# A change to a kernel

A Trainium2 kernel in raw Bass. Each change is traced through the code before it is run; then its result is given, and at the end why.

## The inputs

From the reference program:

~~~python
kernel_name = 'mk_prb_d1_jaxref_r8_b3a478'
_drawn_inputs = setup_inputs
def setup_inputs(seed: int=0):
    np.random.seed(seed)
    _w = jnp.asarray
    def _L0_attn_setup():
        import jax, jax.numpy as jnp
        import numpy as np
        B, N, D_MODEL, H, D_HEAD = (1, 256, 128, 16, 64)
        A0, A1, LIM = (1.0, 1.0, 1.0)
        def _fastmax_causal_p1(q, k, v):
            qn = jnp.max(jnp.linalg.norm(q, axis=-1), axis=-1)[..., None, None]
            kn = jnp.max(jnp.linalg.norm(k, axis=-1), axis=-1)[..., None, None]
            q = LIM * q / qn
            k = LIM * k / kn
            n = q.shape[2]
            kv = jnp.cumsum(k[..., :, None] * v[..., None, :], axis=2)
            num = A0 * jnp.cumsum(v, axis=2) + A1 * jnp.einsum('bhnd,bhnde->bhne', q, kv)
            ksum = jnp.cumsum(k, axis=2)
            den = A0 * jnp.arange(1, n + 1, dtype=q.dtype) + A1 * jnp.einsum('bhnd,bhnd->bhn', q, ksum)
            return num / den[..., None]
        key = jax.random.key(seed)
        ks = jax.random.split(key, 6)
        s = 1.0 / np.sqrt(D_MODEL).astype(np.float32)
        return {'X': jax.random.normal(ks[0], (B, N, D_MODEL), jnp.float32), 'Wq': jax.random.normal(ks[1], (H * D_HEAD, D_MODEL), jnp.float32) * s, 'Wk': jax.random.normal(ks[2], (H * D_HEAD, D_MODEL), jnp.float32) * s, 'Wv': jax.random.normal(ks[3], (H * D_HEAD, D_MODEL), jnp.float32) * s, 'Wo': jax.random.normal(ks[4], (D_MODEL, H * D_HEAD), jnp.float32) * s, 'bo': jnp.zeros((D_MODEL,), jnp.float32)}
    _L0_attn_in = _L0_attn_setup()
    def _L0_ffn_setup():
        import jax, jax.numpy as jnp
        import numpy as np
        NUM_EXPERTS = 8
        TOP_K = 2
        B, T, D, F = (4, 256, 128, 352)
        key = jax.random.key(seed)
        ks = jax.random.split(key, 5)
        return {'x': jax.random.normal(ks[0], (B, T, D), dtype=jnp.float32), 'router_w': jax.random.normal(ks[1], (D, NUM_EXPERTS), dtype=jnp.float32) * 0.02, 'gate_proj': jax.random.normal(ks[2], (NUM_EXPERTS, D, F), dtype=jnp.float32) * 0.02, 'up_proj': jax.random.normal(ks[3], (NUM_EXPERTS, D, F), dtype=jnp.float32) * 0.02, 'down_proj': jax.random.normal(ks[4], (NUM_EXPERTS, F, D), dtype=jnp.float32) * 0.02}
    _L0_ffn_in = _L0_ffn_setup()
    _d = {'L0_attn_X': _L0_attn_in['X'], 'L0_attn_Wq': _L0_attn_in['Wq'], 'L0_attn_Wk': _L0_attn_in['Wk'], 'L0_attn_Wv': _L0_attn_in['Wv'], 'L0_attn_Wo': _L0_attn_in['Wo'], 'L0_attn_bo': _L0_attn_in['bo'], 'L0_ffn_router_w': _L0_ffn_in['router_w'], 'L0_ffn_gate_proj': _L0_ffn_in['gate_proj'], 'L0_ffn_up_proj': _L0_ffn_in['up_proj'], 'L0_ffn_down_proj': _L0_ffn_in['down_proj']}
    _x0 = _d['L0_attn_X']
    _d['L0_attn_X'] = jax.random.normal(jax.random.fold_in(jax.random.key(seed), 1), (8, 1024, 128), dtype=_x0.dtype)
    del _x0
    return _d
def setup_inputs(seed=0):
    import zlib
    import numpy as np
    out = dict(_drawn_inputs(seed))
    spreads = {'L0_attn_bo': (0.0, 0.42)}
    factors = {'L0_ffn_router_w': 8.0,
     'L0_ffn_gate_proj': 8.0,
     'L0_ffn_up_proj': 8.0,
     'L0_ffn_down_proj': 8.0,
     'L0_attn_Wq': 8.0,
     'L0_attn_Wk': 8.0}
    for name, (base, spread) in spreads.items():
        noise = np.random.default_rng([zlib.crc32(name.encode()), seed]).standard_normal(out[name].shape)
        drawn = base * np.exp(spread * noise) if base else spread * noise
        out[name] = jnp.asarray(drawn.astype(out[name].dtype))
    for name, factor in factors.items():
        out[name] = (out[name] * factor).astype(out[name].dtype)
    return out
~~~

## The kernel

This version passes the check below. Parts that the changes do not touch are left out, as marked.

~~~python
import numpy as np
import concourse.bass as bass
from concourse import mybir
from contextlib import ExitStack
B, N, D = 8, 1024, 128
H, DH = 16, 64
E, F = 8, 352
P = 128
C = B * N // P
CB = N // P
HP = H // 2
NCP = CB // 2
SUB = 2 * CB
V1 = DH + 1
K2 = 2
TILES = K2 * C + E
# ... lines 17 to 21 left out
SPARE = E + TAIL
RT = 8
# ... lines 24 to 26 left out
XR = 2 * CB
NB = 8
EPS = 1e-5
def build(nc, x, wkq, wv, wo, bo, rw, gate_up_w, down_head, down_tail, out):
# ... lines 31 to 34 left out
    ys_d = nc.dram_tensor("expert_rows", (K2 * B * N + SPARE * P, D), f32, kind="Internal").ap()
    ctx = ExitStack()
    with ctx:
        at = [nc.sbuf_base]
        def place(name, shape, dt=f32, size=4):
            n = size
            for d in shape[1:]:
                n *= d
            t = nc.alloc_sbuf_tensor_at(name, shape, dt, offset=at[0])
            at[0] += -(-n // 32) * 32
            return t
        at[0] = -(-at[0] // 32) * 32
# ... lines 47 to 50 left out
        causal = place("causal", [P, DH])
        before, ones = place("before", [P, P], bf16, 2), place("ones", [P, P], bf16, 2)
        nsel, psel = place("nsel", [P, 32]), place("psel", [P, P])
        fmask, floor = place("fmask", [P, 4]), place("floor", [P, 1])
        negf = place("negf", [P, 2])
# ... lines 56 to 61 left out
        iop, dump = place("iop", [P, 1]), place("dump", [P, RT], i32)
# ... lines 63 to 73 left out
        m1, m2, mm, wtop = place("m1", [P, CB]), place("m2", [P, CB]), place("mm", [P, CB]), place("wtop", [P, K2, CB])
# ... lines 75 to 77 left out
        xsr = place("xsr", [P, 4, SUB])
        mx = place("mx", [P, NCP, 2, 2])
        mxa, ra, rb, rc = (place(n, [P, 2, 2]) for n in ("mxa", "ra", "rb", "rc"))
        cq, R = place("cq", [P, 2]), place("R", [P, 4, 2])
        cvec = place("cvec", [P, HP])
        cntf = place("cntf", [P, 2])
        VC = place("VC", [P, 2, HP, V1], bf16, 2)
        sel = place("sel", [P, SUB, DH], bf16, 2)
        over_w = at[0]
        Wh, Wl = place("Wh", [P, 2 * H * DH], f32r), place("Wl", [P, 2 * H * DH], f32r)
# ... lines 88 to 94 stand in the diff
        ks = place("ks", [P, NCP, HP, 2 * P])
        qs = place("qs", [P, NCP, HP, 2 * P])
        over_v = at[0]
        vaug = place("vaug", [P, 2, 2, HP, V1])
        A_at = at[0]
        A = place("A", [P, 2, 2, HP, DH])
        kn = place("kn", [P, 2, HP, DH])
        st_at = at[0]
        st = place("st", [P, 4, HP, V1])
        num_at = at[0]
        num = place("num", [P, HP, 2, DH])
        numT = place("numT", [P, HP, P])
        yv = place("yv", [P, HP, DH])
        rden = place("rden", [P, 2, 2, 4])
        end_att = at[0]
        at[0] = over_w
        gu = place("gu", [P, E, 2, F])
        assert at[0] <= over_x
        at[0] = over_x
        dn = place("dn", [P, FT, E, D])
        xt = place("xt", [P, RT, ROW])
        xtTh, xtTl = place("xtTh", [P, 2, P], f32r), place("xtTl", [P, 2, P], f32r)
        wd = place("wd", [P, RT, 2])
        wdi = place("wdi", [P, RT], i32)
        sl = place("sl", [P, 2, F])
        act_ = place("act_", [P, 2, FT * P])
        aT = place("aT", [P, 2, FT, P])
        yt = place("yt", [P, RT, D])
        assert at[0] <= shared, (at[0], shared)
# ... lines 124 to 130 stand in the diff
        assert at[0] <= num_at
        at[0] = shared
        guh = place("guh", [P, E, 2, F], f32r)
        at[0] = shared
        ge = place("ge", [P, TILES + 2, E])
        iot = place("iot", [P, TILES + 2])
        tef = place("tef", [P, TILES + 2])
        rowf = place("rowf", [P, TILES + 2])
        assert at[0] <= shared + 4 * 2 * P * HP * 2
        at[0] = shared + 4 * 2 * P * HP * NCP
        gul = place("gul", [P, E, 2, F], f32r)
        at[0] = shared + 4 * 2 * P * HP * NCP
        blank2 = place("blank2", [P, E, ROW])
        at[0] = shared
        er = place("er", [P, OB, K2, CB, D])
        ot = place("ot", [P, OB, CB, D])
        end4 = at[0]
        assert max(end_att, end4) <= nc.sbuf_usable_end, (end_att, end4, nc.sbuf_usable_end)
        bank = [ctx.enter_context(nc.psum_tensor(f"bank{n}", [P, 512], f32)) for n in range(NB)]
# ... lines 150 to 155 left out
        x_in, w_in = [sem(f"x_in{n}") for n in range(B)], [sem(f"w_in{n}") for n in range(5)]
        s_pool, s_const, s_late = sem("s_pool"), sem("s_const"), sem("s_late")
        s_chain, s_bs, s_stat, s_sqrt, s_rs = sem("s_chain"), sem("s_bs"), sem("s_stat"), sem("s_sqrt"), sem("s_rs")
        s_wh, s_wl, s_wrl, s_wvh, s_wvl = sem("s_wh"), sem("s_wl"), sem("s_wrl"), sem("s_wvh"), sem("s_wvl")
        z_tail, z_out = sem("z_tail"), sem("z_out")
        n_xn = sem("n_xn")
        a_x, a_l, a_f, a_n, a_vc, a_c, a_r, a_KT, a_S, a_D, a_I, a_N, a_V, a_T, a_O = (
            sem(f"a_{n}") for n in ("x", "l", "f", "n", "vc", "c", "r", "KT", "S", "D", "I", "N", "V", "T", "O"))
        e_xh, e_xs, e_L, e_f, e_sq, e_mx, e_xsr, e_vcf, e_vc, e_R, e_c, e_rk, e_kn, e_A, e_st, e_rd, e_num, e_v, e_nT, e_y = (
            sem(f"e_{n}") for n in ("xh", "xs", "L", "f", "sq", "mx", "xsr", "vcf", "vc", "R", "c", "rk", "kn", "A", "st",
                                    "rd", "num", "v", "nT", "y"))
        e_n1 = sem("e_n1")
        s_mx, s_croot, s_mm, s_exp, s_rows = sem("s_mx"), sem("s_croot"), sem("s_mm"), sem("s_exp"), sem("s_rows")
# ... lines 169 to 174 left out
        f_xt, f_sc = [sem(f"f_xt{n}") for n in range(RT)], [sem(f"f_sc{n}") for n in range(RT)]
# ... lines 176 to 182 left out
            return n * (c + AHEAD) + k + 1
        def start_ahead(eng, *pairs, spare=0):
            for s, n in pairs:
                eng.sem_inc(s, n * AHEAD - spare)
# ... lines 187 to 196 stand in the diff
            return [("l", G)]
        def uses_fills(G, qk):
            return [("f", G, 4 * qk + g) for g in range(4)]
# ... lines 200 to 207 left out
        def uses_D(g):
            return [("D", g, t, hg) for hg in range(2) for t in range(1 if g % CB == CB - 1 else 2)]
# ... lines 210 to 213 left out
        def psum_order():
            for j in range(2):
                yield from uses_x(j)
            for j in range(NCP):
                yield from uses_fills(j, 0)
# ... lines 219 to 229 stand in the diff
            yield from uses_KT(0)
            yield ("C", 0)
            yield from uses_S(0)
            yield from uses_D(0)
            yield from uses_KT(1)
            for g in range(C):
                b, c = g // CB, g % CB
                G, more = NCP * (b + 1) + c // 2, b < B - 1
# ... lines 238 to 282 left out
        def pbank(*job):
            return bank[AT[job] % NB]
# ... lines 285 to 356 left out
        def _(pool):
            start_ahead(pool, (o_a, 1), (f_wi, 1))
            for t in o_out:
                pool.sem_inc(t, 16)
            pool.memset(ident[:], 0.0).then_inc(s_pool, 1)
            pool.wait_ge(s_pool, 1)
            pool.affine_select(out=ident[:], in_=ident[:], compare_op=ALU.not_equal, fill=1.0,
                               base=0, pattern=[[-1, P]], channel_multiplier=1).then_inc(s_const, 1)
# ... lines 365 to 372 left out
            pool.affine_select(out=tri[:], in_=tri[:], compare_op=ALU.is_ge, fill=0.0,
                               base=0, pattern=[[1, P]], channel_multiplier=-1).then_inc(s_late, 1)
            pool.affine_select(out=before[:], in_=before[:], compare_op=ALU.is_gt, fill=0.0,
                               base=0, pattern=[[1, P]], channel_multiplier=-1).then_inc(s_late, 1)
            pool.iota(ord8[:], pattern=[[-1, E]], base=E, channel_multiplier=0,
                      allow_small_or_imprecise_dtypes=True).then_inc(s_late, 1)
            pool.iota(run[:], pattern=[[CAP, E]], base=0, channel_multiplier=0,
                      allow_small_or_imprecise_dtypes=True).then_inc(s_late, 1)
            pool.iota(iop[:], pattern=[[0, 1]], base=0, channel_multiplier=1,
                      allow_small_or_imprecise_dtypes=True).then_inc(s_late, 1)
            pool.iota(cntf[:, 0:1], pattern=[[0, 1]], base=0, channel_multiplier=DH,
                      allow_small_or_imprecise_dtypes=True).then_inc(s_late, 1)
            pool.iota(meta[:].rearrange("p (b c) k m -> p b c k m", b=B)[:, :, :, :, 0],
                      pattern=[[N, B], [1, CB], [B * N, K2]], base=0, channel_multiplier=CB,
                      allow_small_or_imprecise_dtypes=True).then_inc(s_late, 1)
            pool.memset(first[:, :, 0:1], 0.0).then_inc(s_late, 1)
            pool.iota(dump[:], pattern=[[P, RT]], base=K2 * B * N, channel_multiplier=1).then_inc(s_late, 1)
            pool.wait_ge(s_late, 9)
            for g in range(4):
                pool.affine_select(out=psel[:], in_=psel[:], compare_op=ALU.not_equal, fill=1.0, base=-32 * g,
                                   pattern=[[-1, 2], [0, DH]], channel_multiplier=1).then_inc(s_late, 1)
                pool.wait_ge(s_late, 10 + g)
            for n in range(6):
                pool.affine_select(out=sel[:], in_=sel[:], compare_op=ALU.not_equal, fill=1.0,
# ... lines 397 to 410 stand in the diff
            def scatter(g, k):
                pool.indirect_dma_start(xs_d, bass.IndirectOffsetOnAxis(ap=slot[:, g % XR, k:k + 1], axis=0),
                                        xn[:, g % XR, :], None).then_inc(c_out[k][g % 2], 16)
# ... lines 414 to 419 left out
            for b in range(B):
# ... lines 421 to 423 left out
                if b == B - 1:
                    pool.wait_ge(a_N, 2 * (b * CB + 1) + 2)
# ... lines 426 to 429 left out
                    pool.iota(iot[:], pattern=[[1, TILES + 2]], base=0, channel_multiplier=0,
                              allow_small_or_imprecise_dtypes=True).then_inc(s_blank, 1)
                    pool.wait_ge(s_blank, 5)
                    pool.wait_ge(r_pad, 1)
                    for e in range(E):
                        pool.indirect_dma_start(xs_d, bass.IndirectOffsetOnAxis(ap=pad[:, e:e + 1], axis=0),
# ... lines 436 to 442 stand in the diff
                        second(g - 1)
                second(b * CB + CB - 1)
            pool.wait_ge(a_V, 2 * C)
# ... lines 446 to 449 left out
            pool.memset(act_[:], 0.0).then_inc(f_ms, 1)
            pool.memset(wd[:], 0.0).then_inc(f_ms, 1)
            pool.memset(aT[:], 0.0).then_inc(f_ms, 1)
# ... lines 453 to 459 stand in the diff
                    pool.wait_ge(f_wi, ev(1, i))
                    pool.wait_ge(f_yt, ev(1, i))
                    pool.sem_inc(s_pass, 1)
# ... lines 463 to 469 stand in the diff
                    pool.wait_ge(o_in[s], 16 * K2 * (b4 + 1))
                    pool.tensor_tensor(er[:, s, 0], er[:, s, 0], er[:, s, 1], ALU.add).then_inc(o_a, 1)
        @block.scalar
        def _(act):
# ... lines 474 to 478 left out
            def normalise(g):
# ... lines 480 to 483 left out
                act.activation(xn[:, g % XR, 0:D], xa[:, g, :], ACT.Identity,
                               scale=rstd[:, g % XR:g % XR + 1], bias=nmr[:, g % XR:g % XR + 1]).then_inc(n_xn, 1)
            def x_hi(G):
                act.wait_ge(a_x, G + 1)
                act.activation(xTh[:, G % NCP].rearrange("p c i -> p (c i)"), pbank("x", G)[:, 0:2 * P], ACT.Copy).then_inc(e_xh, 1)
# ... lines 489 to 496 left out
            def keys_out(g):
                act.wait_ge(a_KT, g + 1)
                for par in range(2):
                    act.activation(kn[:, par].rearrange("p h e -> p (h e)"), pbank("KT", g, par)[:], ACT.Copy).then_inc(e_kn, 1)
            def values_out(g):
                for par in range(2):
                    act.wait_ge(a_V, 2 * g + par + 1)
                    act.activation(vaug[:, g % 2, par, :, 0:DH], pbank("V", g, par)[:].rearrange("p (h e) -> p h e", e=DH),
                                   ACT.Copy).then_inc(e_v, 1)
            def heads_out(g):
                for h in range(2):
                    act.wait_ge(a_T, 2 * g + h + 1)
                    act.activation(numT[:, 4 * h:4 * h + 4, :].rearrange("p h i -> p (h i)"), pbank("T", g, h)[:],
                                   ACT.Copy).then_inc(e_nT, 1)
            def scale_q(b, c):
                act.wait_ge(e_c, b + 1)
                for p in range(4 if c == 0 else 0, HP):
                    q_ = qs[:, c // 2, p, P * (c % 2):P * (c % 2) + P]
                    last = act.activation(q_, q_, ACT.Copy, scale=cvec[:, p:p + 1])
                last.then_inc(e_q, 1)
            def scale_root(b):
# ... lines 518 to 536 stand in the diff
            for n in range(2):
                act.activation(Wvh[:, 512 * n:512 * n + 512], wvraw[:, 512 * n:512 * n + 512], ACT.Copy).then_inc(s_wvh, 1)
            for j in range(NCP):
                for f in range(4):
                    square(j, f)
                if j < 2:
                    x_hi(j + 2)
# ... lines 544 to 557 left out
            for g in range(C):
# ... lines 559 to 582 left out
                if c == rank_at(b):
                    act.wait_ge(s_mm, b + 1)
                    act.activation(mm[:], mm[:], ACT.Exp).then_inc(s_exp, 1)
# ... lines 586 to 600 left out
                if b == B - 1 and c >= 6:
                    if c == 6:
                        act.wait_ge(f_w, 16)
                        act.wait_ge(a_N, 2 * (g - 1) + 2)
                        act.wait_ge(f_te, 1)
                    for e in range(4 * (c - 6), 4 * (c - 6) + 4):
                        act.activation(guh[:, e], gu[:, e], ACT.Copy).then_inc(f_wh, 1)
            heads_out(C - 1)
            act.preload_act_table(ACT.Silu)
            def tile_hi(i, s):
                act.wait_ge(f_xT, ev(1, i))
                act.wait_ge(f_u, ev(1, i - 2))
                act.activation(xtTh[:, s, :], bank[0][:, 0:P], ACT.Copy).then_inc(f_xTh, 1)
            def result(i, r, s, uses):
                act.wait_ge(f_y, ev(1, i))
                act.wait_ge(f_sc[r], 16 * uses)
                act.activation(yt[:, r, :], bank[6 + s][:, 0:D], ACT.Copy, scale=wd[:, r, 1:2]).then_inc(f_yt, 1)
            tile_hi(0, 0)
            with act.Fori(0, TILES // RT) as i4:
                for r in range(RT):
                    i, s = i4 * RT + r, r % 2
                    tile_hi(i + 1, 1 - s)
# ... lines 623 to 629 stand in the diff
            with act.Fori(0, B // OB) as b4:
                for s in range(OB):
                    b = b4 * OB + s
                    act.wait_ge(o_b, ev(1, b))
                    act.dma_start(out[bass.ds(b, 1)].rearrange("a p c d -> p (a c) d"), ot[:, s]).then_inc(o_out[s], 16)
        @block.vector
        def _(dve):
            start_ahead(dve, (f_xTl, 1), (f_wd, 1), (f_act, 1), (o_b, 1))
            start_ahead(dve, (f_aTc, 1), spare=1)
            links = [0]
            def link(ins):
                links[0] += 1
                ins.then_inc(s_chain, 1)
                dve.wait_ge(s_chain, links[0])
            def rsqrt(dst, val, root, tmp):
                link(dve.reciprocal(dst, root))
                link(dve.tensor_tensor(tmp, dst, dst, ALU.mult))
                link(dve.tensor_tensor(tmp, tmp, val, ALU.mult))
# ... lines 648 to 653 left out
            def batch_stats(b):
                dve.wait_ge(s_bs, CB * (b + 1))
                for c in range(CB):
                    links[0] += 1
                    dve.bn_aggr(mv[:, c, :], bns[:, c, :]).then_inc(s_chain, 1)
                dve.wait_ge(s_chain, links[0])
                dve.tensor_scalar(tv[:], mv[:, :, 1], EPS, None, ALU.add).then_inc(s_stat, 1)
            def batch_scale(b):
# ... lines 662 to 664 left out
                dve.scalar_tensor_tensor(nmr[:, cs], mv[:, :, 0], -1.0, rstd[:, cs], ALU.mult, ALU.mult).then_inc(s_rs, 1)
            def weights_lo(n):
                o = slice(512 * n, 512 * n + 512)
                dve.wait_ge(s_wh, n + 1)
                dve.tensor_tensor(Wl[:, o], wraw[:, o], Wh[:, o], ALU.subtract).then_inc(s_wl, 1)
            def x_lo(G):
# ... lines 671 to 675 left out
                dve.tensor_reduce(xs[:, 4 * j:4 * j + 4], src[:, 0:2 * P].rearrange("p (s i) -> p s i", i=DH),
                                  AX.X, ALU.add).then_inc(e_xs, 1)
# ... lines 678 to 686 left out
            def norm_max(G, qk):
                dve.wait_ge(a_n, 2 * G + qk + 1)
                dve.tensor_reduce(mx[:, G % NCP, qk, :], pbank("n", G, qk)[:].rearrange("p (l i) -> p l i", l=2),
                                  AX.X, ALU.max).then_inc(e_mx, 1)
            def values_before(b):
                dve.wait_ge(e_xs, NCP * (b + 1))
                link(dve.tensor_tensor_scan(pre[:, 1:SUB + 1], onesf[:], xs[:], 0.0, ALU.mult, ALU.add))
                dve.tensor_copy(xsr[:, 0:3, :], pre[:, 0:SUB].unsqueeze(1).broadcast_to([P, 3, SUB])).then_inc(e_xsr, 1)
            def values_parts(b):
                dve.wait_ge(a_vc, b + 1)
                src = pbank("VC", b)[:].rearrange("p (h e) -> p h e", e=DH)
                part = VC[:, b % 2, :, 0:DH]
                yf, sf = yv[:].rearrange("p h e -> p (h e)"), pbank("VC", b)[:]
                link(dve.tensor_copy(part, src))
                links[0] += 1
                dve.scalar_tensor_tensor(yv[:], part, negf[:, 0:1], src, ALU.mult, ALU.add).then_inc(s_chain, 1)
                dve.wait_ge(s_chain, links[0])
                dve.sem_inc(e_vcf, 1)
                link(dve.tensor_copy(part, yv[:]))
                link(dve.scalar_tensor_tensor(yv[:], part, negf[:, 1:2], yv[:], ALU.mult, ALU.add))
                dve.tensor_copy(part, yv[:]).then_inc(e_vc, 1)
            def scale_of(b):
                dve.wait_ge(e_mx, 2 * NCP * (b + 1))
# ... lines 710 to 714 left out
                dve.tensor_tensor(R[:], cq[:].unsqueeze(1).broadcast_to([P, 4, 2]),
                                  fmask[:].unsqueeze(2).broadcast_to([P, 4, 2]), ALU.mult).then_inc(e_R, 1)
            def scale_out(b):
# ... lines 718 to 720 left out
                dve.tensor_copy(cvec[:], pbank("C", b)[:, 0:HP]).then_inc(e_c, 1)
                dve.wait_ge(e_c, b + 1)
                q_ = qs[:, 0, 0:4, 0:P]
                dve.tensor_tensor(q_, q_, cvec[:, 0:4].unsqueeze(2).broadcast_to([P, 4, P]), ALU.mult).then_inc(e_q0, 1)
            def mask(g):
                dve.wait_ge(a_S, g + 1)
                for par in range(2):
                    dve.scalar_tensor_tensor(A[:, g % 2, par], pbank("S", g, par)[:].rearrange("p (h i) -> p h i", i=DH), 1.0,
                                             causal[:].unsqueeze(1).broadcast_to([P, HP, DH]), ALU.add, ALU.mult).then_inc(e_A, 1)
            def heads(g):
                for hg in range(2):
                    dve.wait_ge(a_N, 2 * g + hg + 1)
# ... lines 733 to 735 left out
                    for par in range(2):
                        v = pbank("N", g, hg, par)[:, 0:4 * V1].rearrange("p (h e) -> p h e", e=V1)
                        dve.wait_ge(e_rd, 4 * g + 2 * hg + par + 1)
                        if par == 0:
                            dve.tensor_tensor(num[:, 4 * hg:4 * hg + 4, 0, :], v[:, :, 0:DH],
                                              rden[:, hg, 0].unsqueeze(2).broadcast_to([P, 4, DH]), ALU.mult).then_inc(e_num, 1)
                            continue
                        for t in range(2):
                            last = dve.tensor_tensor(num[halves(t), 4 * hg:4 * hg + 4, 1, :], v[halves(1 - t), :, 0:DH],
                                                     rden[halves(1 - t), hg, 1].unsqueeze(2).broadcast_to([DH, 4, DH]), ALU.mult)
                            last.then_inc(e_num if t == 1 else e_n1, 1)
            def state(g):
                b, c = g // CB, g % CB
                for t in range(1 if c == CB - 1 else 2):
                    for hg in range(2):
                        s, hs = 2 * c + t, slice(4 * hg, 4 * hg + 4)
                        dve.wait_ge(a_D, 2 * g + hg + 1)
                        d = pbank("D", g, t, hg)[:, 0:4 * V1]
# ... lines 754 to 761 stand in the diff
                                dve.wait_ge(e_st, st_no(b, c, 0, hg))
                            dve.tensor_tensor(new, d, st[:, s % 4, hs, :].rearrange("p h e -> p (h e)"), ALU.add).then_inc(e_st, 1)
            def attended(g):
                dve.wait_ge(a_O, g + 1)
                dve.tensor_tensor(xa[:, g, :], pbank("O", g)[:, 0:D], xa[:, g, :], ALU.add).then_inc(e_y, 1)
            def add_bias(b):
                if b == 0:
                    dve.wait_ge(w_in[4], 32)
                dve.wait_ge(n_xn, CB * (b + 1))
                xb = xa[:, b * CB:(b + 1) * CB, :]
                link(dve.tensor_tensor(xb, xb, bob[:].unsqueeze(1).broadcast_to([P, CB, D]), ALU.add))
            bc = [P, CB, E]
            full = [P, TILES + 2, E]
            def first_of(best, src, k):
                link(dve.tensor_tensor(eqw[:], src, best[:].unsqueeze(2).broadcast_to(bc), ALU.is_equal))
                link(dve.tensor_tensor(eqw[:], eqw[:], ord8[:].unsqueeze(1).broadcast_to(bc), ALU.mult))
# ... lines 778 to 784 stand in the diff
                Lb = L[:, b % 2]
                link(dve.tensor_reduce(m1[:], Lb, AX.X, ALU.max))
                first_of(m1, Lb, 0)
                link(dve.scalar_tensor_tensor(L2[:].rearrange("p c e -> p (c e)"),
# ... lines 789 to 795 stand in the diff
                dve.tensor_copy(rowsum[:], rowf32[:]).then_inc(s_rows, 1)
                link(dve.tensor_tensor_scan(incl[:].rearrange("p e c -> p (e c)"), first[:].rearrange("p e c -> p (e c)"),
                                            ohs[:].rearrange("p e c -> p (e c)"), 0.0, ALU.mult, ALU.add))
                link(dve.tensor_tensor(incl[:], incl[:], ohs[:], ALU.subtract))
            def place_rows(b):
                dve.wait_ge(a_r, b + 1)
                cs = slice(b * CB, (b + 1) * CB)
                src = pbank("R", b)
                link(dve.tensor_tensor(t8[:], src[:, 0:E], run[:], ALU.add))
                dve.tensor_tensor(run[:], src[:, E:2 * E], run[:], ALU.add).then_inc(e_rk, 1)
                link(dve.tensor_tensor(incl[:], incl[:], t8[:].unsqueeze(2).broadcast_to([P, E, CB]), ALU.add))
                for k in range(K2):
                    links[0] += 1
                    dve.tensor_tensor(posn[:, k], oh[:, k], incl[:].rearrange("p e c -> p c e"), ALU.mult).then_inc(s_chain, 1)
                dve.wait_ge(s_chain, links[0])
                link(dve.tensor_reduce(slf[:], posn[:], AX.X, ALU.add))
# ... lines 812 to 817 left out
            def pads_of():
                dve.wait_ge(e_rk, B)
                links[0] += 1
                dve.memset(tile_e[:], 0).then_inc(s_chain, 1)
# ... lines 822 to 834 left out
            def rows_of():
# ... lines 836 to 840 left out
                dve.tensor_copy(tile_e[:, 2:TILES + 2], tef[:, 0:TILES]).then_inc(f_te, 1)
            for t, v in ((nsel, 0.0), (fmask, 0.0), (floor, 1.0), (negf, -1.0)):
                links[0] += 1
                dve.memset(t[:], v).then_inc(s_chain, 1)
            dve.wait_ge(s_chain, links[0])
            dve.memset(nsel[0:DH, 0:1], 1.0).then_inc(s_const, 1)
            dve.memset(nsel[DH:P, 1:2], 1.0).then_inc(s_const, 1)
            for g in range(4):
                dve.memset(fmask[32 * g:32 * g + 32, g:g + 1], 1.0).then_inc(s_const, 1)
                dve.memset(floor[32 * g:32 * g + 2, :], 0.0).then_inc(s_const, 1)
            for n in range(2):
                dve.memset(negf[DH * n:DH * n + 16, 0:1], 0.0).then_inc(s_const, 1)
                dve.memset(negf[DH * n:DH * n + 32, 1:2], 0.0).then_inc(s_const, 1)
# ... lines 854 to 861 left out
            dve.wait_ge(s_wh, 5)
            dve.tensor_tensor(rwl[:], rwf[:], rwh[:], ALU.subtract).then_inc(s_wrl, 1)
            weights_lo(2)
            weights_lo(3)
            for j in range(NCP):
                for f in range(4):
                    copy_fill(j, f)
                if j == 0:
                    for n in range(2):
                        o = slice(512 * n, 512 * n + 512)
                        dve.wait_ge(s_wvh, n + 1)
                        dve.tensor_tensor(Wvl[:, o], wvraw[:, o], Wvh[:, o], ALU.subtract).then_inc(s_wvl, 1)
# ... lines 874 to 879 stand in the diff
                    for c in range(CB, 2 * CB):
                        chunk_stats(c)
                    batch_stats(1)
                for f in range(4, 8):
# ... lines 884 to 907 stand in the diff
            mask(0)
            state(0)
            for g in range(C):
                b, c = g // CB, g % CB
                G, more = NCP * (b + 1) + c // 2, b < B - 1
                if c == 0 and g > 0:
# ... lines 914 to 922 stand in the diff
                    scale_out(b + 1)
                    state(g + 1)
                    mask(g + 1)
# ... lines 926 to 928 left out
                if c == 5 and more:
                    x_lo(G + 1)
                    values_before(b + 1)
                if c > 0:
                    attended(g - 1)
                if g + 1 < C:
                    state(g + 1)
# ... lines 936 to 942 stand in the diff
                    mask(g + 2)
                if c == rank_at(b):
                    place_rows(b)
# ... lines 946 to 954 left out
                if more:
                    if c > 0:
                        norm_max(G - 1 + c % 2, 1 - c % 2)
                    for f in range(4):
                        copy_fill(G, 4 * (c % 2) + f)
# ... lines 960 to 966 stand in the diff
                    dve.wait_ge(s_blank, 5)
                    tiles_of()
                if b == B - 1 and c == 4:
# ... lines 970 to 972 left out
                if b == B - 1 and c >= 6:
                    for e in range(4 * (c - 6), 4 * (c - 6) + 4):
                        dve.wait_ge(f_wh, e + 1)
                        dve.tensor_tensor(gul[:, e], gu[:, e], guh[:, e], ALU.subtract).then_inc(f_wl, 1)
            attended(C - 1)
            def tile_lo(i, s):
                dve.wait_ge(f_xTh, ev(1, i))
                dve.tensor_tensor(xtTl[:, s, :], bank[0][:, 0:P], xtTh[:, s, :], ALU.subtract).then_inc(f_xTl, 1)
            def tile_meta(i, r):
                dve.wait_ge(f_wi, ev(1, i - RT))
                dve.wait_ge(f_yt, ev(1, i - RT))
                dve.tensor_copy(wd[:, r, :], xt[:, r, D:D + 2]).then_inc(f_wd, 1)
# ... lines 985 to 991 left out
            with dve.Fori(0, TILES // RT) as i4:
                for r in range(RT):
# ... lines 994 to 1000 left out
                    dve.tensor_tensor(act_[:, s, 0:F], bank[3 + s][:, 0:F], sl[:, s, :], ALU.mult).then_inc(f_act, 1)
            hidden_out(TILES - 1, 1)
            barrier(dve, 1)
            with dve.Fori(0, B // OB) as b4:
                for s in range(OB):
# ... lines 1006 to 1008 left out
                    dve.tensor_tensor(ot[:, s], er[:, s, 0], xa[:, bass.ds(b * CB, CB), :], ALU.add).then_inc(o_b, 1)
        @block.tensor
        def _(pe):
# ... lines 1012 to 1018 left out
            def transpose_x(G):
                wait_bank(pe, "x", G)
                pe.wait_ge(n_xn, 2 * G + 2)
                for i in range(2):
                    last = pe.transpose(pbank("x", G)[:, P * i:P * i + P], xn[:, (2 * G + i) % XR, 0:D], ident[:])
                last.then_inc(a_x, 1)
            def fill(G, f):
# ... lines 1026 to 1031 left out
                for i in range(2):
                    w = slice(P * (2 * f + i), P * (2 * f + i) + P)
                    last = split3(pbank("f", G, f)[:, 2 * P * i:2 * P * i + 2 * P].rearrange("p (c i) -> p c i", c=2),
                                  Wh[:, w], Wl[:, w], xTh[:, j], xTl[:, j])
                last.then_inc(a_f, 1)
            def logits(G):
# ... lines 1038 to 1041 left out
                for i in range(2):
                    last = split3(pbank("l", G)[:, E * i:E * i + E], xTh[:, j, i], xTl[:, j, i], rwh[:], rwl[:])
                last.then_inc(a_l, 1)
            def norms(G, qk):
                wait_bank(pe, "n", G, qk)
                pe.wait_ge(e_sq, 8 * G + 4 * qk + 4)
                for g in range(4):
                    last = pe.matmul(pbank("n", G, qk)[32 * g:32 * g + 32, :], nsel[:], sq[:, g], start=True, stop=True,
                                     tile_position=(0, 32 * g))
                last.then_inc(a_n, 1)
            def values(g):
                j, i = g // 2 % NCP, g % 2
                for par in range(2):
                    wait_bank(pe, "V", g, par)
                    if g == 0:
                        pe.wait_ge(s_wvl, par + 1)
                    w = slice(512 * par, 512 * par + 512)
# ... lines 1059 to 1070 stand in the diff
                pe.wait_ge(e_R, b + 1)
                if b == 0:
                    pe.wait_ge(s_late, 19)
                pe.matmul(pbank("C", b)[:, 0:HP], psel[:], R[:].rearrange("p g l -> p (g l)"), start=True, stop=True).then_inc(a_c, 1)
            def rank(b):
                wait_bank(pe, "R", b)
                pe.wait_ge(s_rows, b + 1)
                pe.matmul(pbank("R", b)[:, 0:E], before[:], rowsum[:], start=True, stop=True)
                pe.matmul(pbank("R", b)[:, E:2 * E], ones[:], rowsum[:], start=True, stop=True).then_inc(a_r, 1)
            def tokens(g, t):
                o = P * (g % 2) + DH * t
                return g // 2 % NCP, slice(o, o + DH)
            def keys(g):
# ... lines 1084 to 1086 left out
                j, w = g // 2 % NCP, slice(P * (g % 2), P * (g % 2) + P)
                for p in range(HP):
                    for par in range(2):
                        last = pe.transpose(pbank("KT", g, par)[:, DH * p:DH * p + DH], ks[halves(par), j, p, w],
                                            ident[halves(par), halves(par)], tile_position=(DH * par, 0))
                last.then_inc(a_KT, 1)
            def scores(g):
# ... lines 1094 to 1098 left out
                for p in range(HP):
                    for t in range(2):
                        for par in range(2):
                            j, w = tokens(g, t)
                            last = pe.matmul(pbank("S", g, par)[halves(t), DH * p:DH * p + DH], ks[halves(par), j, p, w],
                                             qs[halves(par), j, p, w], start=True, stop=True)
                last.then_inc(a_S, 1)
            def heads_from(g):
# ... lines 1107 to 1109 left out
                for hg in range(2):
# ... lines 1111 to 1119 left out
                    for i in range(4):
                        for t in range(2):
                            if c == 0 and t == 0:
                                continue
                            for par in range(2):
                                j, w = tokens(g, t)
                                last = pe.matmul(at_(hg, par, t, i), qs[halves(par), j, 4 * hg + i, w],
# ... lines 1127 to 1130 left out
                for hg in range(2):
                    pe.wait_ge(a_I, 2 * g + hg + 1)
                    for i in range(4):
                        for t in range(2):
                            for par in range(2):
                                r = halves(t)
                                last = pe.matmul(at_(hg, par, t, i), A[r, g % 2, par, 4 * hg + i, :], vaug[r, g % 2, par, 4 * hg + i, :],
                                                 start=False, stop=(i == 3))
                    last.then_inc(a_N, 1)
            def outer(g):
# ... lines 1141 to 1143 left out
                for hg in range(2):
                    for t in ts:
                        wait_bank(pe, "D", g, t, hg)
                    for i in range(4):
                        for t in ts:
                            for par in range(2):
                                r = halves(t)
                                last = pe.matmul(pbank("D", g, t, hg)[halves(par), V1 * i:V1 * i + V1], kn[r, par, 4 * hg + i, :],
                                                 vaug[r, g % 2, par, 4 * hg + i, :], start=True, stop=True)
                    last.then_inc(a_D, 1)
            def turn(g):
                for h in range(2):
# ... lines 1156 to 1158 left out
                    for i in range(4):
                        last = pe.transpose(pbank("T", g, h)[:, P * i:P * i + P],
                                            num[:, 4 * h + i].rearrange("p a e -> p (a e)"), ident[:])
                    last.then_inc(a_T, 1)
            def project(g):
                wait_bank(pe, "O", g)
                if g == 0:
                    pe.wait_ge(w_in[4], 32)
                pe.wait_ge(e_nT, 2 * g + 2)
                for p in range(HP):
                    last = pe.matmul(pbank("O", g)[:, 0:D], numT[:, p, :], WoT[:, p, :], start=(p == 0), stop=(p == HP - 1))
                last.then_inc(a_O, 1)
            pe.wait_ge(s_const, 15)
            transpose_x(0)
            transpose_x(1)
            for j in range(NCP):
                for f in range(4):
                    fill(j, f)
# ... lines 1177 to 1188 stand in the diff
            keys(0)
            spread(0)
            scores(0)
            outer(0)
            keys(1)
            for g in range(C):
                b, c = g // CB, g % CB
                G, more = NCP * (b + 1) + c // 2, b < B - 1
# ... lines 1197 to 1255 left out
            def transpose_hidden(i, s):
                pe.wait_ge(f_act, ev(1, i))
                pe.wait_ge(f_aTc, ev(1, i - 1))
                for t in range(FT):
                    last = pe.transpose(bank[5][:, P * t:P * t + P], act_[:, s, P * t:P * t + P], ident[:])
                last.then_inc(f_aT, 1)
            def down_(i, s, ex):
                pe.wait_ge(f_aTc, ev(1, i))
                pe.wait_ge(f_yt, ev(1, i - 2))
                for t in range(FT):
                    last = pe.matmul(bank[6 + s][:, 0:D], aT[:, s, t, :], dn[:, t, bass.ds(ex, 1), :].rearrange("p a f -> p (a f)"),
# ... lines 1267 to 1323 left out
~~~

## The check

Each version is built for the chip and then run in the instruction-level simulator with its race detector on. The run must end, and the outputs must be finite and agree with the reference within bounds. A version can fail by a data race, a semaphore race, a deadlock, NaN or inf, wrong values, a read of memory that it has not written, or a refusal by the build. The simulator fills memory that was never written with NaN and refuses most reads of bytes that still belong to an earlier tile.

## Change 1, to the kernel above

~~~diff
--- before.py
+++ after.py
@@ -88,7 +88,8 @@
         sq = place("sq", [P, 4, 512])
         over_x = at[0]
         xTh, xTl = place("xTh", [P, NCP, 2, P], f32r), place("xTl", [P, NCP, 2, P], f32r)
-        at[0] += 4 * 4 * NCP * P - 512
+        wvraw = place("wvraw", [P, H * DH])
+        at[0] += 4 * 3 * NCP * P - 2560
         Wvh, Wvl = place("Wvh", [P, H * DH], f32r), place("Wvl", [P, H * DH], f32r)
         xn = place("xn", [P, XR, ROW])
         shared = at[0]
@@ -124,7 +125,6 @@
         at[0] = A_at
         wraw = place("wraw", [P, 2 * H * DH])
         at[0] = num_at
-        wvraw = place("wvraw", [P, H * DH])
         tri = place("tri", [P, P])
         at[0] = st_at
         blank = place("blank", [P, TAIL, ROW])
@@ -187,10 +187,12 @@
         def barrier(eng, n):
             eng.drain().then_inc(phase, 1)
             eng.wait_ge(phase, 5 * n)
+        def landed(r):
+            return 1 if r < RT - 2 else 2
         def halves(n):
             return slice(DH * n, DH * n + DH)
         def rank_at(b):
-            return 2 if b < B - 1 else 1
+            return 3 if b < B - 1 else 1
         def uses_x(G):
             return [("x", G)]
         def uses_logits(G):
@@ -219,11 +221,12 @@
                 yield from uses_logits(j)
                 if j < 2:
                     yield from uses_x(j + 2)
+                if j == 2:
+                    yield ("VC", 0)
                 if j > 0:
                     yield from uses_norm(j - 1, 1)
                 yield from uses_fills(j, 1)
                 yield from uses_norm(j, 0)
-            yield ("VC", 0)
             yield from uses_V(0)
             yield from uses_norm(3, 1)
             yield from uses_V(1)
@@ -397,14 +400,14 @@
                                    base=-(DH * (n // 3) + SUB * (n % 3)), pattern=[[-1, SUB], [0, DH]],
                                    channel_multiplier=1).then_inc(s_late, 1)
                 pool.wait_ge(s_late, 14 + n)
-            for n in range(2):
-                for r in range(RT):
+            for r in range(RT):
+                for n in range(landed(r)):
                     if n > 0:
                         pool.wait_ge(f_sc[r], 16)
-                    pool.indirect_dma_start(ys_d, bass.IndirectOffsetOnAxis(ap=dump[:, r:r + 1], axis=0),
-                                            blank[:, 0, 0:D], None).then_inc(f_sc[r], 16)
+                    pool.indirect_dma_start(ys_d, bass.IndirectOffsetOnAxis(ap=dump[0:16, r:r + 1], axis=0),
+                                            blank[0:16, 0, 0:D], None).then_inc(f_sc[r], 16)
             for r in range(RT):
-                pool.wait_ge(f_sc[r], 32)
+                pool.wait_ge(f_sc[r], 16 * landed(r))
             def put_meta(g, k):
                 pool.tensor_copy(xn[:, g % XR, D:D + 2], meta[:, g, k, :]).then_inc(c_m[k], 1)
                 pool.wait_ge(c_m[k], g + 1)
@@ -436,7 +439,7 @@
                                                 blank2[:, e, :], None).then_inc(z_out, 16)
                 for c in range(CB):
                     g = b * CB + c
-                    pool.wait_ge(a_N, 2 * (b * CB + (3 + c if b < B - 1 else 2 + c // 2)) + 1)
+                    pool.wait_ge(a_N, 2 * (b * CB + (4 + c if b < B - 1 else 2 + c // 2)) + 1)
                     put_meta(g, 0)
                     scatter(g, 0)
                     if c > 0:
@@ -453,7 +456,7 @@
             with pool.Fori(0, TILES // RT) as i4:
                 for r in range(RT):
                     i = i4 * RT + r
-                    pool.wait_ge(f_sc[r], 16 * (i4 + 2))
+                    pool.wait_ge(f_sc[r], 16 * (i4 + landed(r)))
                     pool.wait_ge(f_wd, ev(1, i))
                     pool.sem_inc(s_pass, 1)
                     pool.tensor_copy(wdi[:, r:r + 1], wd[:, r, 0:1]).then_inc(f_wi, 1)
@@ -463,7 +466,7 @@
                     pool.indirect_dma_start(ys_d, bass.IndirectOffsetOnAxis(ap=wdi[:, r:r + 1], axis=0),
                                             yt[:, r, :], None).then_inc(f_sc[r], 16)
             for r in range(RT):
-                pool.wait_ge(f_sc[r], 16 * (TILES // RT + 2))
+                pool.wait_ge(f_sc[r], 16 * (TILES // RT + landed(r)))
             barrier(pool, 1)
             with pool.Fori(0, B // OB) as b4:
                 for s in range(OB):
@@ -518,19 +521,20 @@
                 act.wait_ge(s_mx, b + 1)
                 act.activation(ra[:], mxa[:], ACT.Sqrt).then_inc(s_croot, 1)
             act.preload_act_table(ACT.Sqrt)
-            act.wait_ge(w_in[0], 16)
-            for n in range(2):
+            def weights_hi(n):
+                act.wait_ge(w_in[n // 2], 16)
                 act.activation(Wh[:, 512 * n:512 * n + 512], wraw[:, 512 * n:512 * n + 512], ACT.Copy).then_inc(s_wh, 1)
+            weights_hi(0)
             batch_root(0)
+            weights_hi(1)
             for g in range(4):
                 normalise(g)
-            act.wait_ge(w_in[1], 16)
-            for n in range(2, 4):
-                act.activation(Wh[:, 512 * n:512 * n + 512], wraw[:, 512 * n:512 * n + 512], ACT.Copy).then_inc(s_wh, 1)
+            x_hi(0)
+            weights_hi(2)
+            x_hi(1)
+            weights_hi(3)
             act.wait_ge(w_in[2], 16)
             act.activation(rwh[:], rwf[:], ACT.Copy).then_inc(s_wh, 1)
-            x_hi(0)
-            x_hi(1)
             for g in range(4, CB):
                 normalise(g)
             act.wait_ge(w_in[3], 16)
@@ -623,7 +627,7 @@
                     act.wait_ge(f_g, ev(1, i))
                     act.wait_ge(f_act, ev(1, i - 2))
                     act.activation(sl[:, s, :], bank[1 + s][:, 0:F], ACT.Silu).then_inc(f_sl, 1)
-                    result(i - 2, (r - 2) % RT, s, i4 + 2 if r >= 2 else i4 + 1)
+                    result(i - 2, (r - 2) % RT, s, i4 + 1)
             result(TILES - 2, RT - 2, 0, TILES // RT + 1)
             result(TILES - 1, RT - 1, 1, TILES // RT + 1)
             barrier(act, 1)
@@ -754,8 +758,8 @@
                         new = st[:, (s + 1) % 4, hs, :].rearrange("p h e -> p (h e)")
                         if s == 0:
                             dve.wait_ge(z_tail, 16)
-                            for t_ in f_sc:
-                                dve.wait_ge(t_, 32)
+                            for r in range(RT):
+                                dve.wait_ge(f_sc[r], 16 * landed(r))
                             dve.tensor_copy(new, d).then_inc(e_st, 1)
                         else:
                             if t == 1:
@@ -778,7 +782,7 @@
                 link(dve.tensor_reduce(slf[:, 0], eqw[:], AX.X, ALU.max))
                 link(dve.tensor_tensor(oh[:, k], ord8[:].unsqueeze(1).broadcast_to(bc),
                                        slf[:, 0].unsqueeze(2).broadcast_to(bc), ALU.is_equal))
-            def choose(b):
+            def choose_first(b):
                 if b == 0:
                     dve.wait_ge(s_late, 8)
                 dve.wait_ge(e_L, NCP * (b + 1))
@@ -789,7 +793,9 @@
                                               oh[:, 0].rearrange("p c e -> p (c e)"), -3.0e38,
                                               Lb.rearrange("p c e -> p (c e)"), ALU.mult, ALU.add))
                 link(dve.tensor_reduce(m2[:], L2[:], AX.X, ALU.max))
-                dve.tensor_tensor(mm[:], m2[:], m1[:], ALU.subtract).then_inc(s_mm, 1)
+                link(dve.tensor_tensor(mm[:], m2[:], m1[:], ALU.subtract))
+                dve.sem_inc(s_mm, 1)
+            def choose_second():
                 first_of(m2, L2[:], 1)
                 link(dve.tensor_tensor(ohs[:], oh[:, 0].rearrange("p c e -> p e c"), oh[:, 1].rearrange("p c e -> p e c"), ALU.add))
                 link(dve.tensor_reduce(rowf32[:], ohs[:], AX.X, ALU.add))
@@ -874,6 +880,9 @@
                 logits_out(j)
                 if j < 2:
                     x_lo(j + 2)
+                if j == 1:
+                    dve.wait_ge(s_late, 9)
+                    values_before(0)
                 if j > 0:
                     norm_max(j - 1, 1)
                 if j == 1:
@@ -884,24 +893,23 @@
                     copy_fill(j, f)
                 norm_max(j, 0)
                 if j == 2:
+                    dve.wait_ge(s_late, 9)
+                    dve.wait_ge(s_const, 15)
+                    for n in range(2):
+                        links[0] += 1
+                        dve.tensor_copy(causal[halves(n), :], tri[halves(n), halves(n)]).then_inc(s_chain, 1)
+                    links[0] += 1
+                    dve.tensor_scalar(cntf[DH:P, 0:1], cntf[DH:P, 0:1], -float(DH * DH), None, ALU.add).then_inc(s_chain, 1)
+                    links[0] += 1
+                    dve.tensor_scalar(cntf[:, 1:2], negf[:, 0:1], 1.0, None, ALU.add).then_inc(s_chain, 1)
+                    dve.wait_ge(s_chain, links[0])
+                    link(dve.tensor_tensor(cntf[:, 0:1], cntf[:, 0:1], cntf[:, 1:2], ALU.mult))
+                    for n in range(2):
+                        links[0] += 1
+                        dve.tensor_copy(VC[:, n, :, DH], cntf[:, 0:1].broadcast_to([P, HP])).then_inc(s_chain, 1)
+                    dve.wait_ge(s_chain, links[0])
+                    values_parts(0)
                     batch_scale(1)
-            dve.wait_ge(s_late, 9)
-            dve.wait_ge(s_const, 15)
-            for n in range(2):
-                links[0] += 1
-                dve.tensor_copy(causal[halves(n), :], tri[halves(n), halves(n)]).then_inc(s_chain, 1)
-            links[0] += 1
-            dve.tensor_scalar(cntf[DH:P, 0:1], cntf[DH:P, 0:1], -float(DH * DH), None, ALU.add).then_inc(s_chain, 1)
-            links[0] += 1
-            dve.tensor_scalar(cntf[:, 1:2], negf[:, 0:1], 1.0, None, ALU.add).then_inc(s_chain, 1)
-            dve.wait_ge(s_chain, links[0])
-            link(dve.tensor_tensor(cntf[:, 0:1], cntf[:, 0:1], cntf[:, 1:2], ALU.mult))
-            for n in range(2):
-                links[0] += 1
-                dve.tensor_copy(VC[:, n, :, DH], cntf[:, 0:1].broadcast_to([P, HP])).then_inc(s_chain, 1)
-            dve.wait_ge(s_chain, links[0])
-            values_before(0)
-            values_parts(0)
             norm_max(3, 1)
             scale_of(0)
             scale_out(0)
@@ -914,9 +922,9 @@
                     attended(g - 1)
                 heads(g)
                 if c == CB - 1 and more:
-                    norm_max(G, 0)
                     for f in range(4, 8):
                         copy_fill(G, f)
+                    norm_max(G, 0)
                     norm_max(G, 1)
                     scale_of(b + 1)
                     attended(g - 1)
@@ -936,7 +944,8 @@
                 if c == 6 and more:
                     values_parts(b + 1)
                 if c == 0 and not more:
-                    choose(b)
+                    choose_first(b)
+                    choose_second()
                 if c == 0:
                     mask(g + 1)
                 if c < CB - 2:
@@ -960,7 +969,9 @@
                     if c % 2 == 0:
                         logits_out(G)
                     if c == 1:
-                        choose(b)
+                        choose_first(b)
+                    if c == 2:
+                        choose_second()
                 if b == B - 1 and c == 2:
                     pads_of()
                 if b == B - 1 and c == 3:
@@ -1059,12 +1070,12 @@
                     split3(pbank("V", g, par)[:], xTh[:, j, i], xTl[:, j, i], Wvh[:, w], Wvl[:, w]).then_inc(a_V, 1)
             def sums(b):
                 wait_bank(pe, "VC", b)
+                if b == 0:
+                    pe.wait_ge(w_in[3], 16)
                 pe.wait_ge(e_xsr, b + 1)
-                for n, w in enumerate((Wvh, Wvl)):
-                    for par in range(2):
-                        last = pe.matmul(pbank("VC", b)[halves(par), :], xsr[:].rearrange("p a s -> p (a s)"),
-                                         w[:, 512 * par:512 * par + 512].bitcast(f32), start=(n == 0), stop=(n == 1),
-                                         tile_position=(0, DH * par))
+                for par in range(2):
+                    last = pe.matmul(pbank("VC", b)[halves(par), :], xsr[:].rearrange("p a s -> p (a s)"),
+                                     wvraw[:, 512 * par:512 * par + 512], start=True, stop=True, tile_position=(0, DH * par))
                 last.then_inc(a_vc, 1)
             def spread(b):
                 wait_bank(pe, "C", b)
@@ -1177,12 +1188,13 @@
                 logits(j)
                 if j < 2:
                     transpose_x(j + 2)
+                if j == 2:
+                    sums(0)
                 if j > 0:
                     norms(j - 1, 1)
                 for f in range(4, 8):
                     fill(j, f)
                 norms(j, 0)
-            sums(0)
             values(0)
             norms(3, 1)
             values(1)
~~~

### Trace

1. Hunks in order.
 - `wvraw` moves from `num_at` to directly after `xTl`; the gap shrinks; `tri` slides down to `num_at`.
 - `landed(r)` is added: 1 for r<6, 2 for r=6,7. `rank_at` goes 2→3 for b<B-1.
 - `("VC", 0)` moves to j==2 in the bank order.
 - Pool's priming scatters: `landed(r)` per slot, 16 rows each. Pool's `a_N` pace: 3+c→4+c. Pool's `f_sc` waits use `landed`.
 - Scalar prologue: `weights_hi` interleaved with `batch_root(0)`, `normalise`, `x_hi`. `result` waits uniformly for `i4 + 1`.
 - Vector: `state` waits by `landed`; `choose` is split in two; `values_before(0)` at j==1; the causal/cntf/VC setup and `values_parts(0)` at j==2; `norm_max(G, 0)` moves after the fills at c==7; `choose_second` runs at c==2.
 - PE: `sums` reads raw `wvraw` with one f32 matmul per half, and moves to j==2.

2. Layout. `xTh` and `xTl` are 4·2·128·4 = 4096 bytes each. The old gap was 4·4·4·128−512 = 7680. The new one is `wvraw` 4096 + (6144−2560 = 3584) = 7680. `Wvh` and `shared` keep their addresses, so the total does not grow.

3. What else owns `wvraw`'s bytes, over_x+8192..12288? `dn` is FT·8·128·4; with FT=3 (352 over 128) that is 12288 bytes, so `dn[:, 2]` lies exactly on `wvraw`. `xt` starts at +12288, above it. `sums(b)` now reads `wvraw` through b=7, which PE issues in batch 6: `values_parts(b + 1)` consumes it at c==6. The `dn` load itself is left out. Its first two thirds lie on `xTh`/`xTl`, which the last `values` reads in batch 7, so a load waiting on any increment of that late PE work also follows `sums(7)`, since matmuls complete in program order. A tail load issued early into the former gap would collide; no printed line shows one.

4. `tri` now lies on `num` (4096 bytes) instead of `numT`. Its last reader is `dve.tensor_copy(causal...)` at j==2, followed by `dve.wait_ge(s_chain, links[0])`. The first writer of `num` is `heads(0)`, later on the same engine. That wait closes it.

5. Does `sums(0)` read only written data? `wvraw`: `pe.wait_ge(w_in[3], 16)`. `xsr`: `e_xsr` ≥ 1 from `values_before(0)`, which needs `e_xs` = 4. At j==1 Vector has just run `x_lo(3)`, and `x_lo(2)` ran at j==0; the calls for 0 and 1 are in left-out lines. `s_late` ≥ 9 is awaited before it. The dropped `s_const` 15 wait covers only ident, nsel, fmask, floor and negf: 1+2+8+4 = 15. None feeds the scan. The fill of `xsr[:, 3]` is not printed.

6. Operand legality: stationary `xsr` is f32, 4·16 = 64 columns; moving is f32, 512 columns, one bank. The two halves write partitions 0–63 and 64–127. The Trainium skill's PSUM page gives the `first_mm` clear as bank × written quadrants, so the second `start=True` leaves the first half alone. One product with raw weights replaces the sum of the two parts; the result is the same quantity. `values(0)` still waits for `s_wvl` itself.

7. Bank order with VC moved. Counting positions, taking banks in printed order: x0,x1 at 0,1; j=0 takes 2–12; j=1 takes 13–24; j=2 has fills 25–28, l 29, VC 30, n(1,1) 31, fills 32–35, n(2,0) 36; j=3 fills start at 37. Both `psum_order` and PE put VC after the logits and before `norms(1,1)`. If banks go round by eight, VC's bank returns at 38, f(3,1). Could f(3,1) wait on something behind itself? Its release is `values_parts(0)`, run by Vector after `norm_max(2,0)`, which needs position 36. 36 precedes 38, so there is no cycle.

8. `values_parts(0)` uses `yv` at num_at+8192, clear of `tri` and of `wraw`, which covers A's 8192 bytes exactly. VC's count column and `negf` are ready after `s_const` 15 and the chain waits in the same moved block.

9. `f_sc` arithmetic. Slot 0, i4=0: primed 16; `result(0, 0, ...)` at r=2 waits 16·1. Middle, i4=3, slot 4: 16·(1+3), and the wait is 16·4. Slot 6 holds 32 after priming; tile 6 is handled at i4=1, r=0, waiting 16·2, before any real scatter of that slot. In general, tile (i4−1)·8+6 has 2+(i4−1) = i4+1 completed. The final `result(TILES - 2, ...)` waits TILES/8+1 = 2+(TILES/8−1). Slots 6 and 7 need two primings precisely for this. Pool waits i4+`landed`, which equals the prior count.

10. The second priming waits for `f_sc[r]` 16, so two DMAs never fill one count together. All 16 engines post on SWDGE whatever the shape, as the Trainium skill's DMA page says, so 16 rows still add 16. Indices `dump[0:16, r]` are distinct. `state` at s==0 waits `16 * landed(r)` before writing `st` over `blank`.

11. Split choice. `choose_first(b)` leaves m1, m2, L2 and `oh[:, 0]`; one chunk later `choose_second` reads m2, L2 and oh. Between them comes c==2 work; `place_rows` runs at c==3, so nothing printed overwrites these. `s_mm` is raised after a `link`, so `mm` is complete before Scalar's `Exp`. Exp waits `s_mm` at c==3; Vector raised it at the end of c==1. `s_rows` rises at c==2, before the rank step, if PE follows `rank_at`; its call is left out. In the last batch both halves run at c==0, with rank at 1.

12. Pool pace. For b=6, c=7 the wait is 2·(48+11)+1 = 119, chunk 59, the last batch's c=3. Pool then does the blank fills that Vector awaits at c==3 by `dve.wait_ge(s_blank, 5)`. Vector's `heads(59)` earlier in that trip already needs `a_N` 120, so Pool's 119 has been met. For earlier batches, scatter of g=7 waits chunk 11; `normalise(23)` reuses that `xn` slot, and its position is unprinted.

13. Scalar prologue. `batch_root(0)` now precedes `weights_hi(1)`. A cycle would need Vector to run `weights_lo(1)` before `batch_stats(0)`; lines 854–861 are left out. `x_hi(1)` needs `n_xn` 4, and `normalise(0..3)` precedes it. `s_wh` still totals 5.

14. `norm_max(G, 0)` after four fills at c==7 only delays release of one bank. PE would have to need that bank for f(G,7) or before; its order there is left out, and five jobs (n plus four fills) alone do not wrap eight banks.

15. Weighing. No printed line yields a fault. Remaining doubts are a hang from unprinted order (steps 12–14) and an early `dn` tail load (step 3). The riskiest new access is `sums` reading `wvraw`, closed at its start by `pe.wait_ge(w_in[3], 16)`. The forecast is that the version should pass.

Verdict before the run: it passes the check (chance of passing: 73 in 100).

### Result

The version passed the check. It also gave the right result on a Trainium2 chip.

## Why change 1 passed

A near version failed with a data race:

~~~text
RaceCondition: Single-core race (core 0)
READ(onesf_76) without proper synchronization with prior op WRITE(onesf_76) which is Pool instruction #14, but this READ is only synchronized with Pool instructions through #7.
Prior Instruction I-467 :  PL Memset out=[dt.float32@onesf_76_set:[[16, 128], [1, 16]]] mode=Const constant=1065353216  update:S[s_pool]++1
[cut]
~~~

From that version to this one:

~~~diff
--- before.py
+++ after.py
@@ -882,4 +882,5 @@
                     x_lo(j + 2)
                 if j == 1:
+                    dve.wait_ge(s_late, 9)
                     values_before(0)
                 if j > 0:
~~~

The easiest break is the move of `values_before(0)` from after the prologue loop into `j == 1`. Its scan reads `onesf[:]`, which Pool fills by a memset that raises `s_pool`, not `s_late`. In the kernel before the change, `dve.wait_ge(s_late, 9)` stood after the loop, ahead of that call. The moved setup block took one such wait to `j == 2`, which is too late for the scan. The changed version therefore has its own `dve.wait_ge(s_late, 9)` directly ahead of `values_before(0)`.

The near version lacks just that line. Its message reports a read of `onesf_76` against the Pool memset I-467, Pool instruction #14, with the reader ordered only through #7. The part of it shown does not name the reader; among the printed lines only the `tensor_tensor_scan` reads `onesf`, and the added wait stands directly before the call that runs it.

The deciding rule comes from the message: a read needs synchronization that reaches the producer, here a wait. How `s_late` at 9 reaches an `s_pool` memset is not printed: it may be a wait on `s_pool` in the Pool lines left out, or Pool's own order, since the message counts Pool instructions "through #7". The version's pass shows that the checker finds the order complete, and the chip run gave the right result.

The trace in hindsight. Step 5 decided it: it saw "`s_late` ≥ 9 is awaited before it" and listed what the absent `s_const` wait covers, 1+2+8+4 = 15. It never named `onesf` as the scan's operand, nor its Pool memset, so the real risk was closed only in part, and step 15 called `wvraw` the riskiest access instead. Steps 3, 5, 7, 11, 12, 13 and 14 leaned on left-out lines: the `dn` load, the fill of `xsr[:, 3]` and earlier `x_lo` calls, the bank assignment, PE's rank call, `normalise`'s position, Vector's opening and PE's order. The pass settles those doubts for the simulated run, the hang risks included.

To carry over. When a call moves ahead of a setup block, list every operand it reads, constants included, and check that a wait reaching each operand's producer still stands before the new place.
